# Expert phase of the routed FFN: hi and lo weights side by side, a wide product per term with a two-step combine, and the last softmax exponent on the Scalar engine

A Trainium2 kernel in raw Bass, reviewed for correctness before it was run.

## The reference

~~~python
import numpy as np
import jax
import jax.numpy as jnp
def _softmax(x, axis=-1):
    return jax.nn.softmax(x, axis=axis)
def _gelu(x):
    return jax.nn.gelu(x, approximate=True)
def _silu(x):
    return jax.nn.silu(x)
def _sigmoid(x):
    return jax.nn.sigmoid(x)
def _layernorm(x, axis=-1, eps=1e-05):
    m = jnp.mean(x, axis=axis, keepdims=True)
    v = jnp.var(x, axis=axis, keepdims=True)
    return (x - m) / jnp.sqrt(v + eps)
def _scatter_add(tgt, idx, src, axis=0):
    return tgt.at[idx].add(src)
def _segment_sum(src, seg, n):
    return jax.ops.segment_sum(src, seg, n)
kernel_name = 'mk_adj_ffn_d1_adj_r2_488191'
def setup_inputs(seed: int=0):
    np.random.seed(seed)
    _w = jnp.asarray
    def _rec_inputs():
        import jax
        import jax.numpy as jnp
        _gk = jax.random.key(seed)
        x = -0.0005207 + 1.001 * jax.random.normal(jax.random.fold_in(_gk, 1), (8192, 128), jnp.float32)
        _a = jax.random.bernoulli(jax.random.fold_in(_gk, 2), 0.000488281, (8192, 8192))
        _a = jnp.logical_or(_a, jnp.eye(8192, dtype=bool))
        _af = _a.astype(jnp.float32)
        _af = _af / jnp.maximum(_af.sum(-1, keepdims=True), 1.0)
        adj = _af
        return (x, adj)
    x, adj = _rec_inputs()
    def _L0_gnn_setup():
        import jax, jax.numpy as jnp
        import numpy as np
        N = 4096
        IN_DIM = 128
        OUT_DIM = 128
        key = jax.random.key(seed)
        k1, k2, k3 = jax.random.split(key, 3)
        features = jax.random.normal(k1, (N, IN_DIM), dtype=jnp.float32)
        A = jax.random.uniform(k2, (N, N), dtype=jnp.float32)
        A = A / jnp.sum(A, axis=-1, keepdims=True)
        weight = jax.random.normal(k3, (IN_DIM * 2, OUT_DIM), dtype=jnp.float32) * np.sqrt(6.0 / (IN_DIM * 2 + OUT_DIM))
        bias = jnp.zeros((OUT_DIM,), dtype=jnp.float32)
        return {'features': features, 'A': A, 'weight': weight, 'bias': bias}
    _L0_gnn_all = _L0_gnn_setup()
    _L0_gnn_in = {k: v for k, v in _L0_gnn_all.items() if k in ('weight', 'bias')}
    del _L0_gnn_all
    def _L0_ffn_setup():
        import jax, jax.numpy as jnp
        import numpy as np
        C = 128
        HID = 512
        E = 8
        TEMP = 1.0
        key = jax.random.key(seed)
        ks = jax.random.split(key, 7)
        x = jax.random.normal(ks[0], (8, 8192, C), dtype=jnp.float32)
        W1 = jax.random.normal(ks[1], (C, HID), dtype=jnp.float32) * 0.02
        b1 = jnp.zeros((HID,), dtype=jnp.float32)
        Wg = jax.random.normal(ks[2], (HID, E), dtype=jnp.float32) * 0.02
        bg = jnp.zeros((E,), dtype=jnp.float32)
        Wd = jax.random.normal(ks[3], (E, HID, C), dtype=jnp.float32) * 0.02
        bd = jnp.zeros((E, C), dtype=jnp.float32)
        return {'x': x, 'W1': W1, 'b1': b1, 'Wg': Wg, 'bg': bg, 'Wd': Wd, 'bd': bd}
    _L0_ffn_all = _L0_ffn_setup()
    _L0_ffn_in = {k: v for k, v in _L0_ffn_all.items() if k in ('W1', 'b1', 'Wg', 'bg', 'Wd', 'bd')}
    del _L0_ffn_all
    return {'x': x, 'adj': adj, 'L0_gnn_weight': _L0_gnn_in['weight'], 'L0_gnn_bias': _L0_gnn_in['bias'], 'L0_ffn_W1': _L0_ffn_in['W1'], 'L0_ffn_b1': _L0_ffn_in['b1'], 'L0_ffn_Wg': _L0_ffn_in['Wg'], 'L0_ffn_bg': _L0_ffn_in['bg'], 'L0_ffn_Wd': _L0_ffn_in['Wd'], 'L0_ffn_bd': _L0_ffn_in['bd']}
def reference(x, adj, L0_gnn_weight, L0_gnn_bias, L0_ffn_W1, L0_ffn_b1, L0_ffn_Wg, L0_ffn_bg, L0_ffn_Wd, L0_ffn_bd):
    import jax
    import jax.numpy as jnp
    def _L0_gnn_ref(features, A, weight, bias):
        import jax, jax.numpy as jnp
        import numpy as np
        N = 4096
        IN_DIM = 128
        OUT_DIM = 128
        agg_feats = jnp.matmul(A, features)
        cat_feats = jnp.concatenate([features, agg_feats], axis=-1)
        out = jnp.einsum('nd,df->nf', cat_feats, weight)
        return jax.nn.relu(out + bias)
    def _L0_ffn_ref(x, W1, b1, Wg, bg, Wd, bd):
        import jax, jax.numpy as jnp
        import numpy as np
        C = 128
        HID = 512
        E = 8
        TEMP = 1.0
        orig_shape = x.shape
        xf = x.reshape(-1, orig_shape[-1])
        H = jax.nn.gelu(xf @ W1 + b1, approximate=False)
        probs = jax.nn.softmax((H @ Wg + bg) / TEMP, axis=-1)
        assign = jnp.argmax(probs, axis=-1)
        out = jnp.zeros_like(xf)
        for e in range(Wd.shape[0]):
            y = H @ Wd[e] + bd[e]
            sel = (assign == e)[:, None]
            out = out + jnp.where(sel, probs[:, e:e + 1] * y, 0.0)
        return out.reshape(orig_shape)
    x = x + _L0_gnn_ref(_layernorm(x, axis=-1), adj, L0_gnn_weight, L0_gnn_bias)
    x = x + _L0_ffn_ref(_layernorm(x, axis=-1)[None], L0_ffn_W1, L0_ffn_b1, L0_ffn_Wg, L0_ffn_bg, L0_ffn_Wd, L0_ffn_bd)[0]
    return x
_drawn_inputs = setup_inputs
def setup_inputs(seed=0):
    import zlib
    import numpy as np
    out = dict(_drawn_inputs(seed))
    spreads = {'L0_gnn_bias': (0.0, 0.1),
     'L0_ffn_b1': (0.0, 0.8),
     'L0_ffn_bg': (0.0, 0.628),
     'L0_ffn_bd': (0.0, 0.8)}
    factors = {'L0_ffn_W1': 7.651, 'L0_ffn_Wg': 7.237, 'L0_ffn_Wd': 8.0}
    for name, (base, spread) in spreads.items():
        noise = np.random.default_rng([zlib.crc32(name.encode()), seed]).standard_normal(out[name].shape)
        drawn = base * np.exp(spread * noise) if base else spread * noise
        out[name] = jnp.asarray(drawn.astype(out[name].dtype))
    for name, factor in factors.items():
        out[name] = (out[name] * factor).astype(out[name].dtype)
    return out
~~~

## The kernel before

This version passed the check below.

Parts that the change does not touch are left out, as marked.

~~~python
from contextlib import ExitStack
import concourse.bass as bass
from concourse import mybir
F32 = mybir.dt.float32
F32R = mybir.dt.float32r
BF16 = mybir.dt.bfloat16
I32 = mybir.dt.int32
U32 = mybir.dt.uint32
ALU = mybir.AluOpType
ACT = mybir.ActivationFunctionType
AX_X = mybir.AxisListType.X
P = 128
N = 8192
D = 128
HID = 512
E = 8
BT = 4
BN = BT * P
NB = N // BN
KH = HID // P
G = 4
NC = N // P // G
RAW = 4
HC = 2
GH = G // HC
NH = NC * HC
HL = 4
XS = 4
REGION = N + P
ROW = D + 4
DUMMY = E * REGION
MAXT = N // P + E
assert MAXT % 12 == 0
PAIRS = MAXT // 2
EPS = 1e-5
RING = 6
C_ID, C_TRI, C_ONE = 0, P, 2 * P
C_IOTA = 3 * P
C_BASE = C_IOTA + E
C_HALF = C_BASE + E + 1
C_E = C_HALF + BT
C_P = C_E + BT * E
C_J = C_P + 1
C_ROW0 = C_J + MAXT
C_LEN = C_ROW0 + P
def kernel_body(nc, x, adj, w12, gnn_b, w1, b1, wg, bg, wd, bd, consts, tokens, out):
    with ExitStack() as ctx:
        def sb(name, shape, dt=F32, stack=ctx):
            return stack.enter_context(nc.sbuf_tensor(name, shape, dt))
        def sem(name):
            return ctx.enter_context(nc.semaphore(name))
        buckets = nc.dram_tensor("buckets", [DUMMY + P, ROW], F32, kind="Internal").ap()
        ps = ctx.enter_context(nc.psum_tensor("ps", [P, 8, 512], F32))
        AGG, TB, HB, GB, ZB = 0, 2, 3, 5, (6, 3)
# ... lines 55 to 104 left out
        one.close()
        two = ctx
        wdraw = sb("wdraw", [P, KH * E * D], F32, two)
        rows2 = sb("rows2", [P, RING, 2, ROW], F32, two)
        tail0 = sb("tail0", [P, 2, 2 * D], F32, two)
        nt = sb("nt", [P, E], F32, two)
        cnt = sb("cnt", [P, E], I32, two)
        cnt2 = sb("cnt2", [P, E], I32, two)
        end = sb("end", [P, E], F32, two)
        past = sb("past", [P, MAXT, E], F32, two)
        pastn = sb("pastn", [P, MAXT, E], F32, two)
        ej = sb("ej", [P, MAXT], F32, two)
        sj = sb("sj", [P, MAXT], F32, two)
        used = sb("used", [P, MAXT], F32, two)
        rj = sb("rj", [P, MAXT], F32, two)
        tab = sb("tab", [P, 2, MAXT], I32, two)
        fill = sb("fill", [P, (RAW * G * BN - KH * E * D - RING * 2 * ROW - 4 * D - 4 * E
                               - 2 * MAXT * E - 6 * MAXT)], F32, two)
        wdh = sb("wdh", [P, KH, E * D], F32R, two)
        wdl = sb("wdl", [P, KH, E * D], F32R, two)
        bdb = sb("bdb", [P, E * D], F32, two)
        xh2 = sb("xh2", [P, 2, 2 * P], F32R, two)
        xl2 = sb("xl2", [P, 2, 2 * P], F32R, two)
        hid2 = sb("hid2", [P, KH, 2 * P], F32, two)
        hh = sb("hh", [P, 2, KH, 2 * P], F32R, two)
        hl = sb("hl", [P, 2, KH, 2 * P], F32R, two)
        ids = sb("ids", [P, 2, 2], U32, two)
        bdh = sb("bdh", [P, E * D], F32R, two)
        bdl = sb("bdl", [P, E * D], F32R, two)
        pick0 = sb("pick0", [P, P], F32R, two)
        o2 = sb("o2", [P, 2, 2, D], F32, two)
        raw_in = [sem(f"raw_in{s}") for s in range(RAW)]
        xg_in = [sem(f"xg_in{s}") for s in range(XS)]
        cst_in, w12_in, gb_in, w1_in, w_in = sem("cst_in"), sem("w12_in"), sem("gb_in"), sem("w1_in"), sem("w_in")
        cast_done, w1h_done, w1l_done, pad_done = sem("cast_done"), sem("w1h_done"), sem("w1l_done"), sem("pad_done")
        hi_done, lo_done, part_done = sem("hi_done"), sem("lo_done"), sem("part_done")
        bn_done, parts_done, var_done = sem("bn_done"), sem("parts_done"), sem("var_done")
        ve_done, rs_done = sem("ve_done"), sem("rs_done")
        nm_done, xn_done, xnt_done = sem("nm_done"), sem("xn_done"), sem("xnt_done")
        turned_done, zu_done, zh_done, zl_done = sem("turned_done"), sem("zu_done"), sem("zh_done"), sem("zl_done")
        agt_done, ag_turned, pre_done, x2_done = sem("agt_done"), sem("ag_turned"), sem("pre_done"), sem("x2_done")
        xh_done, xl_done, h_done, gelu_done = sem("xh_done"), sem("xl_done"), sem("h_done"), sem("gelu_done")
        gate_done, lg_done, mx_done, df_done = sem("gate_done"), sem("lg_done"), sem("mx_done"), sem("df_done")
        ex_done, less_done, cand_done, first_done = sem("ex_done"), sem("less_done"), sem("cand_done"), sem("first_done")
        oh_done, sum_done, prob_done, count_done = sem("oh_done"), sem("sum_done"), sem("prob_done"), sem("count_done")
        at_done, pick_done, slotf_done, slot_done = sem("at_done"), sem("pick_done"), sem("slotf_done"), sem("slot_done")
        run_done, scattered = sem("run_done"), sem("scattered")
        padslot_done, padded, step_done, tab_done = sem("padslot_done"), sem("padded"), sem("step_done"), sem("tab_done")
        wd_in, bd_in, wdh_done, wdl_done = sem("wd_in"), sem("bd_in"), sem("wdh_done"), sem("wdl_done")
        rows_in = [sem(f"rows_in{s}") for s in range(RING)]
        n2_done, t2_done, xh2_done, xl2_done = sem("n2_done"), sem("t2_done"), sem("xh2_done"), sem("xl2_done")
        h2_done, gelu2_done, hh_done, hl_done = sem("h2_done"), sem("gelu2_done"), sem("hh_done"), sem("hl_done")
        y_done, out_done = sem("y_done"), sem("out_done")
        bdh_done, bdl_done, pick_in = sem("bdh_done"), sem("bdl_done"), sem("pick_in")
        o_done = [sem(f"o_done{s}") for s in range(RING)]
        stored = [sem("stored0"), sem("stored1")]
        def ln_index(q):
            return q + NC
        def pad_regions(eng, experts):
            for e in experts:
                r = eng.value_load(padslot[0:1, e:e + 1], min_val=0, max_val=DUMMY)
                eng.dma_start(buckets[bass.ds(r, P), :], padrows[:]).then_inc(padded, 16)
        block = ctx.enter_context(nc.Block())
        @block.sync
        def _(sp):
            def load_x(slot_, g, nth):
                sp.dma_start(xg[:, slot_, :], x[bass.ds(g * P, P), :]).then_inc(xg_in[slot_], 16)
            def load_chunk(b, c):
                if not (isinstance(b, int) and b == 0 and c < RAW):
                    sp.wait_ge(lo_done, b * NH + (c - RAW + 1) * HC)
                sp.dma_start(raw[:, c % RAW, :, :].rearrange("p h n -> p (h n)"), adj[bass.ds((b * NC + c) * P, P), :]).then_inc(raw_in[c % RAW], 16)
            load_x(0, 0, 0)
            sp.dma_start(cst[:], consts).then_inc(cst_in, 16)
# ... lines 178 to 206 left out
            sp.wait_ge(lo_done, NB * NH)
            sp.dma_start(wdraw[:], wd).then_inc(wd_in, 16)
            sp.wait_ge(part_done, NB * NH)
            sp.dma_start(bdb[:], bd.partition_broadcast(P)).then_inc(bd_in, 16)
            def load_rows(k, nth, i):
                for t in range(2):
                    r = sp.value_load(tab[0:1, 0, bass.ds(i * 2 + t, 1)], min_val=0, max_val=DUMMY)
                    sp.dma_start(rows2[:, k, t, :], buckets[bass.ds(r, P), :]).then_inc(rows_in[k], 16)
            sp.wait_ge(pad_done, 1)
            sp.wait_ge(padslot_done, 1)
# ... lines 217 to 227 left out
        def _(act):
            def split_hi(b, c):
                act.wait_ge(raw_in[c % RAW], (b * (NC // RAW) + c // RAW + 1) * 16)
                for h in range(HC):
                    j = c * HC + h
                    if not (isinstance(b, int) and b == 0 and j < HL):
                        act.wait_ge(part_done, b * NH + (j - HL + 1))
                    act.copy(hi[:, j % HL, :], raw[:, c % RAW, h, :]).then_inc(hi_done, 1)
            def start_apply(g):
                act.wait_ge(nm_done, g + 1)
                if g >= 2:
                    act.wait_ge(xnt_done, g - 1)
                for t in range(BT):
                    last = act.activation(xn[:, g % 2, t, :], xg[:, g % XS, t * D:(t + 1) * D], ACT.Identity,
                                          bias=nm[:, g % 2, t:t + 1], scale=rs[:, g % 2, t:t + 1])
                last.then_inc(xn_done, 1)
            def turned_copy(g):
                act.wait_ge(xnt_done, g + 1)
                if g >= 1:
                    act.wait_ge(zu_done, g)
                act.copy(turned[:], ps[:, TB, :]).then_inc(turned_done, 1)
            def z_hi(g):
                act.wait_ge(zu_done, g + 1)
# ... lines 251 to 275 left out
            act.wait_ge(w1_in, 16)
            act.copy(w1h[:], w1raw).then_inc(w1h_done, 1)
            act.wait_ge(w_in, 16 * 4)
            def aggregate_copy(q, s):
                act.wait_ge(part_done, q * NH + NH)
                act.copy(turned[:], ps[:, AGG + s, :]).then_inc(agt_done, 1)
            def ln_hi(q):
                act.wait_ge(xnt_done, ln_index(q) + 1)
                act.copy(xh[:], ps[:, TB, :]).then_inc(xh_done, 1)
            def gelu(q, h):
                act.wait_ge(h_done, q * KH + (h + 1))
                act.activation(hid[:, h, :], ps[:, HB + h % 2, :], ACT.Gelu, bias=b1c[:, h:h + 1]).then_inc(gelu_done, 1)
            def behind(q, s, c):
                if c == 1:
                    aggregate_copy(q, s)
                if c == 9:
                    ln_hi(q)
                if c == 12:
                    gelu(q, 0)
                    gelu(q, 1)
                if c == 14:
                    gelu(q, 2)
                    gelu(q, 3)
            def body(b, s):
                for c in range(NC):
                    behind(b - 1, 1 - s, c)
                    split_hi(b, c)
            body(1, 1)
            with act.Fori(1, NB // 2) as i:
                body(i * 2, 0)
                body(i * 2 + 1, 1)
            for c in range(NC):
                behind(NB - 1, (NB - 1) % 2, c)
            act.wait_ge(padslot_done, 1)
            pad_regions(act, range(E // 2, E))
            act.wait_ge(wd_in, 16)
            act.wait_ge(part_done, NB * NH)
            act.copy(wdh[:].rearrange("p k n -> p (k n)"), wdraw[:]).then_inc(wdh_done, 1)
            act.wait_ge(bd_in, 16)
            act.copy(bdh[:], bdb[:]).then_inc(bdh_done, 1)
            act.copy(pick0[:], cst[:, C_ROW0:C_ROW0 + P]).then_inc(pick_in, 1)
            def ln_hi2(i, s):
                act.wait_ge(t2_done, i + 1)
                act.copy(xh2[:, s, :], ps[:, T2B + s, 0:2 * P]).then_inc(xh2_done, 1)
            def hidden_hi(i, s):
                act.wait_ge(h2_done, i + 1)
                if not (isinstance(i, int) and i == 0):
                    act.wait_ge(hl_done, i)
                for h in range(KH):
                    act.activation(hid2[:, h, :], ps[:, H2B + 2 * s + h // 2, (h % 2) * 2 * P:(h % 2 + 1) * 2 * P],
                                   ACT.Gelu, bias=b1c[:, h:h + 1]).then_inc(gelu2_done, 1)
                act.wait_ge(gelu2_done, i * KH + KH)
                if not (isinstance(i, int) and i < 2):
                    act.wait_ge(y_done, i - 1)
                act.copy(hh[:, s, :, :], hid2[:]).then_inc(hh_done, 1)
            ln_hi2(0, 0)
            ln_hi2(1, 1)
            hidden_hi(0, 0)
# ... lines 334 to 344 left out
        def _(dve):
# ... lines 346 to 349 left out
            def split_lo(b, c):
                for h in range(HC):
                    j = c * HC + h
                    dve.wait_ge(hi_done, b * NH + (j + 1))
                    nc.vector.tensor_tensor(lo[:, j % HL, :], raw[:, c % RAW, h, :], hi[:, j % HL, :].bitcast(F32),
                                            ALU.subtract).then_inc(lo_done, 1)
            def ln_stats(n, tile, v=0):
                for t in range(BT):
                    last = nc.vector.bn_stats(st[:, t, :], tile(t))
                last.then_inc(bn_done, 1)
                dve.wait_ge(bn_done, n + 1)
                nc.vector.tensor_tensor(ms[:, v, :], st[:, :, 1], st[:, :, 4], ALU.add)
                nc.vector.tensor_tensor(md[:], st[:, :, 1], st[:, :, 4], ALU.subtract)
                nc.vector.tensor_tensor(vs[:], st[:, :, 2], st[:, :, 5], ALU.add).then_inc(parts_done, 1)
                dve.wait_ge(parts_done, n + 1)
                nc.vector.scalar_tensor_tensor(out=md[:], in0=md[:], scalar=0.25, in1=md[:],
                                               op0=ALU.mult, op1=ALU.mult)
                nc.vector.tensor_scalar(vs[:], vs[:], 1.0 / D, EPS, ALU.mult, ALU.add).then_inc(var_done, 1)
                dve.wait_ge(var_done, n + 1)
                nc.vector.tensor_tensor(ve[:], md[:], vs[:], ALU.add).then_inc(ve_done, 1)
            def ln_scalars(n, v=0):
                dve.wait_ge(rs_done, n + 1)
                nc.vector.scalar_tensor_tensor(out=nm[:, v, :], in0=ms[:, v, :], scalar=-0.5, in1=rs[:, v, :],
                                               op0=ALU.mult, op1=ALU.mult).then_inc(nm_done, 1)
            def ln_apply(n, tile):
                ln_scalars(n)
                dve.wait_ge(nm_done, n + 1)
                for t in range(BT):
                    last = nc.vector.tensor_scalar(xn[:, 0, t, :], tile(t), rs[:, 0, t:t + 1], nm[:, 0, t:t + 1],
                                                   ALU.mult, ALU.add)
                last.then_inc(xn_done, 1)
            def x_tile(g):
                return lambda t: xg[:, g % XS, t * D:(t + 1) * D]
# ... lines 383 to 385 left out
            def z_lo(g):
# ... lines 387 to 393 left out
                nc.vector.tensor_tensor(zl[:, sl].rearrange("p (t d) -> p t d", t=BT), zu[:, 1::2, :],
                                        zh[:, sl].bitcast(F32).rearrange("p (t d) -> p t d", t=BT),
                                        ALU.subtract).then_inc(zl_done, 1)
            start_stats(0)
            ln_scalars(0, 0)
# ... lines 399 to 414 left out
            dve.wait_ge(w1h_done, 1)
            nc.vector.tensor_tensor(w1l[:], w1raw, w1h[:].bitcast(F32), ALU.subtract).then_inc(w1l_done, 1)
            def residual(q, s):
                dve.wait_ge(ag_turned, q + 1)
                nc.vector.tensor_tensor(pre[:], ps[:, TB, :], u[:, bass.ds(q * BN, BN)], ALU.add).then_inc(pre_done, 1)
                if isinstance(q, int):
                    dve.wait_ge(xg_in[s], 16 * (NC // XS + q // 2 + 1))
# ... lines 422 to 424 left out
                nc.vector.scalar_tensor_tensor(out=rows[:, s, :, 0:D], in0=pre[:].rearrange("p (t d) -> p t d", t=BT),
                                               scalar=0.0, in1=xg[:, s, :].rearrange("p (t d) -> p t d", t=BT),
                                               op0=ALU.max, op1=ALU.add).then_inc(x2_done, 1)
            def x2_tile(s):
                return lambda t: rows[:, s, t, 0:D]
            def ln_lo(q, s):
                dve.wait_ge(xh_done, q + 1)
                nc.vector.tensor_tensor(xl[:], ps[:, TB, :], xh[:].bitcast(F32), ALU.subtract).then_inc(xl_done, 1)
            def row_scalars(q, s):
                nc.vector.tensor_copy(rows[:, s, :, D], rs[:, 0, :])
# ... lines 435 to 447 left out
            def route(r, s, c):
                four = ps[:, GB, 0:BT * E].rearrange("p (t e) -> p t e", t=BT)
                iota = cst[:, C_IOTA:C_IOTA + E].unsqueeze(1).to_broadcast([P, BT, E])
                if c == 0:
                    dve.wait_ge(w_in, 16 * 4)
                    dve.wait_ge(gate_done, r + 1)
                    nc.vector.tensor_tensor(lg[:], four, bgb[:].unsqueeze(1).to_broadcast([P, BT, E]),
                                            ALU.add).then_inc(lg_done, 1)
                if c == 1:
                    dve.wait_ge(lg_done, r + 1)
                    nc.vector.tensor_reduce(mx[:], lg[:], AX_X, ALU.max).then_inc(mx_done, 1)
                    dve.wait_ge(mx_done, r + 1)
                    nc.vector.tensor_tensor(df[:], lg[:], mx[:].unsqueeze(2).to_broadcast([P, BT, E]),
                                            ALU.subtract).then_inc(df_done, 1)
                if c == 2:
                    dve.wait_ge(df_done, r + 1)
                    nc.vector.tensor_scalar(cand[:], df[:], 0.0, float(E), ALU.is_lt, ALU.mult).then_inc(less_done, 1)
                    dve.wait_ge(less_done, r + 1)
                    nc.vector.tensor_tensor(cand[:], cand[:], iota, ALU.add).then_inc(cand_done, 1)
                    dve.wait_ge(cand_done, r + 1)
                    nc.vector.tensor_reduce(first[:], cand[:], AX_X, ALU.min).then_inc(first_done, 1)
                if c == 3:
                    dve.wait_ge(first_done, r + 1)
                    nc.vector.tensor_tensor(oh[:], iota, first[:].unsqueeze(2).to_broadcast([P, BT, E]),
                                            ALU.is_equal).then_inc(oh_done, 1)
                if c == 6:
                    dve.wait_ge(ex_done, r + 1)
                    nc.vector.tensor_reduce(sm[:], ex[:], AX_X, ALU.add).then_inc(sum_done, 1)
                    dve.wait_ge(sum_done, r + 1)
                    nc.vector.reciprocal(rows[:, s, :, D + 2], sm[:]).then_inc(prob_done, 1)
                if c == 8:
                    dve.wait_ge(count_done, r + 1)
                    nc.vector.tensor_tensor(place[:], four, run[:, 0:E].unsqueeze(1).to_broadcast([P, BT, E]),
                                            ALU.add).then_inc(at_done, 1)
                    nc.vector.tensor_copy(rows[:, s, :, D + 3].bitcast(I32), tok[:, bass.ds(r * BT, BT)])
                if c == 9:
                    dve.wait_ge(at_done, r + 1)
                    nc.vector.tensor_tensor(place[:], place[:], oh[:], ALU.mult).then_inc(pick_done, 1)
                    nc.vector.tensor_tensor(run[:, 0:E], run[:, 0:E], ps[:, GB, BT * E:(BT + 1) * E],
                                            ALU.add).then_inc(run_done, 1)
                    dve.wait_ge(pick_done, r + 1)
                    nc.vector.tensor_reduce(slotf[:], place[:], AX_X, ALU.add).then_inc(slotf_done, 1)
                    dve.wait_ge(slotf_done, r + 1)
                    nc.vector.tensor_copy(slot[:, s, :], slotf[:]).then_inc(slot_done, 1)
            def body(b, s, xcount, routed=True):
                for c in range(NC):
                    behind(b - 1, 1 - s, c, xcount)
# ... lines 495 to 509 left out
            steps = [0]
            def then(ins):
                ins.then_inc(step_done, 1)
                steps[0] += 1
                dve.wait_ge(step_done, steps[0])
            dve.wait_ge(lo_done, NB * NH)
            then(nc.vector.tensor_tensor(nt[:], run[:, 0:E], cst[:, C_BASE:C_BASE + E], ALU.subtract))
            then(nc.vector.tensor_scalar(cnt[:], nt[:], float(P - 1), None, ALU.add))
            then(nc.vector.tensor_scalar(cnt2[:], cnt[:], 7, None, ALU.arith_shift_right))
            then(nc.vector.tensor_copy(nt[:], cnt2[:]))
            then(nc.vector.tensor_copy(end[:, 0:1], nt[:, 0:1]))
            for e in range(1, E):
                then(nc.vector.tensor_tensor(end[:, e:e + 1], end[:, e - 1:e], nt[:, e:e + 1], ALU.add))
            js = cst[:, C_J:C_J + MAXT]
            then(nc.vector.tensor_tensor(past[:], js.unsqueeze(2).to_broadcast([P, MAXT, E]),
                                         end[:].unsqueeze(1).to_broadcast([P, MAXT, E]), ALU.is_ge))
            nc.vector.tensor_reduce(ej[:], past[:], AX_X, ALU.add)
            then(nc.vector.tensor_tensor(pastn[:], past[:], nt[:].unsqueeze(1).to_broadcast([P, MAXT, E]), ALU.mult))
            then(nc.vector.tensor_reduce(sj[:], pastn[:], AX_X, ALU.add))
            nc.vector.tensor_scalar(used[:], ej[:], float(E), float(P), ALU.is_lt, ALU.mult)
            then(nc.vector.tensor_tensor(sj[:], js, sj[:], ALU.subtract))
            then(nc.vector.tensor_tensor(sj[:], sj[:], used[:], ALU.mult))
            then(nc.vector.scalar_tensor_tensor(out=rj[:], in0=ej[:], scalar=float(REGION), in1=sj[:],
                                                op0=ALU.mult, op1=ALU.add))
            nc.vector.tensor_copy(tab[:, 0, :], rj[:])
            then(nc.vector.tensor_scalar(ej[:], ej[:], float(E - 1), float(D), ALU.min, ALU.mult))
            nc.vector.tensor_copy(tab[:, 1, :], ej[:]).then_inc(tab_done, 1)
            dve.wait_ge(wdh_done, 1)
            nc.vector.tensor_tensor(wdl[:].rearrange("p k n -> p (k n)"), wdraw[:],
                                    wdh[:].bitcast(F32).rearrange("p k n -> p (k n)"), ALU.subtract).then_inc(wdl_done, 1)
            def normalise2(i, k, rcount):
                dve.wait_ge(rows_in[k], rcount)
                if not (isinstance(i, int) and i < 2):
                    dve.wait_ge(t2_done, i - 1)
                for t in range(2):
                    last = nc.vector.tensor_scalar(tail0[:, k % 2, t * D:(t + 1) * D], rows2[:, k, t, 0:D],
                                                   rows2[:, k, t, D:D + 1], rows2[:, k, t, D + 1:D + 2],
                                                   ALU.mult, ALU.add)
                last.then_inc(n2_done, 1)
            def ln_lo2(i, s):
                dve.wait_ge(xh2_done, i + 1)
                nc.vector.tensor_tensor(xl2[:, s, :], ps[:, T2B + s, 0:2 * P], xh2[:, s, :].bitcast(F32),
                                        ALU.subtract).then_inc(xl2_done, 1)
            def hidden_lo(i, s):
                dve.wait_ge(hh_done, i + 1)
                nc.vector.tensor_tensor(hl[:, s, :, :], hid2[:], hh[:, s, :, :].bitcast(F32),
                                        ALU.subtract).then_inc(hl_done, 1)
            def combine(i, k, ocount):
                s = k % 2
                dve.wait_ge(y_done, i + 1)
                if ocount is not None:
                    dve.wait_ge(stored[s], ocount)
                for t in range(2):
                    last = nc.vector.scalar_tensor_tensor(out=o2[:, s, t, :], in0=ps[:, YB + s, t * D:(t + 1) * D],
                                                          scalar=rows2[:, k, t, D + 2:D + 3],
                                                          in1=rows2[:, k, t, 0:D], op0=ALU.mult, op1=ALU.add)
                last.then_inc(out_done, 1)
                nc.vector.tensor_copy(ids[:, s, :], rows2[:, k, :, D + 3].bitcast(U32)).then_inc(o_done[k], 1)
            dve.wait_ge(bdh_done, 1)
            nc.vector.tensor_tensor(bdl[:], bdb[:], bdh[:].bitcast(F32), ALU.subtract).then_inc(bdl_done, 1)
            normalise2(0, 0, 32)
            normalise2(1, 1, 32)
            ln_lo2(0, 0)
            normalise2(2, 2, 32)
            ln_lo2(1, 1)
            hidden_lo(0, 0)
            def steps2(i, r, k, c_ok=True, n_ok=True, t_ok=True, h_ok=True, ocount=None):
                if t_ok:
                    ln_lo2(i + 2, k % 2)
                if n_ok:
                    normalise2(i + 3, (k + 3) % RING, (r + (k + 3) // RING + 1) * 32)
                if c_ok:
                    combine(i - 1, (k - 1) % RING, ocount)
                if h_ok:
                    hidden_lo(i + 1, (k + 1) % 2)
            def o_count(r, k):
                return r * (32 * RING // 2) + 32 * ((k - 3) // 2 + 1)
            for k in range(RING):
# ... lines 588 to 598 left out
        def _(pool):
            def rstd(n, v=0):
                pool.wait_ge(ve_done, n + 1)
                nc.gpsimd.tensor_tensor(rs[:, v, :], ve[:], cst[:, C_HALF:C_HALF + BT], ALU.pow).then_inc(rs_done, 1)
            def exps(r):
                pool.wait_ge(df_done, r + 1)
                nc.gpsimd.tensor_tensor(ex[:].rearrange("p t e -> p (t e)"), cst[:, C_E:C_E + BT * E],
                                        df[:].rearrange("p t e -> p (t e)"), ALU.pow).then_inc(ex_done, 1)
            def scatter(r, s):
                pool.wait_ge(cst_in, 16)
                pool.wait_ge(slot_done, r + 1)
                pool.wait_ge(prob_done, r + 1)
                for t in range(BT):
                    nc.gpsimd.indirect_dma_start(
                        out=buckets, out_offset=bass.IndirectOffsetOnAxis(ap=slot[:, s, t:t + 1], axis=0),
                        in_=rows[:, s, t, :], in_offset=None).then_inc(scattered, 16)
            nc.gpsimd.memset(padrows[:, 0:D + 3], 0.0)
            nc.gpsimd.memset(padrows[:, D + 3:ROW].bitcast(I32), N).then_inc(pad_done, 1)
            pool.wait_ge(cst_in, 16)
            for g in range(NC):
                if g >= 2:
                    pool.wait_ge(xn_done, g - 1)
                rstd(g, g % 2)
            rstd(ln_index(0))
            with pool.Fori(1, NB // 2) as i:
                for s in range(2):
                    r = i * 2 + (s - 2)
                    exps(r)
                    rstd(ln_index(r + 1))
                    scatter(r, s)
            exps(NB - 2)
            rstd(ln_index(NB - 1))
            scatter(NB - 2, 0)
            exps(NB - 1)
            scatter(NB - 1, 1)
            def store(r, k):
                pool.wait_ge(cst_in, 16)
                pool.wait_ge(o_done[k], r)
                for t in range(2):
                    nc.gpsimd.indirect_dma_start(
                        out=out, out_offset=bass.IndirectOffsetOnAxis(
                            ap=ids[:, k % 2, t:t + 1], axis=0),
                        in_=o2[:, k % 2, t, :], in_offset=None,
                        bounds_check=N - 1, oob_is_err=False).then_inc(stored[k % 2], 16)
            with pool.Fori(1, PAIRS // RING + 1) as i:
                for k in range(RING):
                    store(i, k)
            pool.wait_ge(stored[0], 16 * PAIRS)
            pool.wait_ge(stored[1], 16 * PAIRS)
        @block.tensor
        def _(pe):
            def split_product(dst, ah, al, bh, bl, start, stop):
                nc.tensor.matmul(dst, ah, bh, start=start, stop=False)
                nc.tensor.matmul(dst, ah, bl, start=False, stop=False)
                return nc.tensor.matmul(dst, al, bh, start=False, stop=stop)
            def chunk(b, s, c):
                for j in range(c * HC, (c + 1) * HC):
                    pe.wait_ge(lo_done, b * NH + (j + 1))
                    for g in range(GH):
                        k = j * GH + g
                        zs, ns = slice(k * P, (k + 1) * P), slice(g * BN, (g + 1) * BN)
                        last = split_product(ps[:, AGG + s, :], zh[:, zs], zl[:, zs], hi[:, j % HL, ns],
                                             lo[:, j % HL, ns], start=(k == 0), stop=(k == G * NC - 1))
                    last.then_inc(part_done, 1)
            def turn_norm(n, v=0):
                pe.wait_ge(xn_done, n + 1)
                for t in range(BT):
                    last = nc.tensor.transpose(ps[:, TB, t * P:(t + 1) * P], xn[:, v, t, :], ident)
                last.then_inc(xnt_done, 1)
            def z_and_u(g):
                pe.wait_ge(turned_done, g + 1)
                if g >= 2:
                    pe.wait_ge(zl_done, g - 1)
                for t in range(BT):
                    last = nc.tensor.matmul(ps[:, ZB[g % 2] + t // 2, (t % 2) * 2 * D:(t % 2 + 1) * 2 * D],
                                            turned[:, t * P:(t + 1) * P], w12s[:], start=True, stop=True)
                last.then_inc(zu_done, 1)
            pe.wait_ge(cst_in, 16)
            turn_norm(0, 0)
# ... lines 678 to 692 left out
            def behind(q, s, c):
                if c == 2:
                    pe.wait_ge(agt_done, q + 1)
                    for t in range(BT):
                        last = nc.tensor.transpose(ps[:, TB, t * P:(t + 1) * P], turned[:, t * P:(t + 1) * P], ident)
                    last.then_inc(ag_turned, 1)
                if c == 7:
                    turn_norm(ln_index(q))
                if c in (10, 12):
                    for h in range(c - 10, c - 8):
                        pe.wait_ge(xl_done, q + 1)
                        if c == 12:
                            pe.wait_ge(gelu_done, q * KH + (h - 1))
                        hs = slice(h * P, (h + 1) * P)
                        split_product(ps[:, HB + h % 2, :], w1h[:, hs], w1l[:, hs], xh[:], xl[:],
                                      start=True, stop=True).then_inc(h_done, 1)
                if c == 14:
                    pe.wait_ge(w_in, 16 * 4)
                    pe.wait_ge(gelu_done, q * KH + KH)
                    for t in range(BT):
                        for h in range(KH):
                            last = nc.tensor.matmul(ps[:, GB, t * E:(t + 1) * E], hid[:, h, t * P:(t + 1) * P],
                                                    wgs[:, h, :], start=(h == 0), stop=(h == KH - 1))
                    last.then_inc(gate_done, 1)
            def count(r, c):
                if c == 5:
# ... lines 719 to 724 left out
                    for t in range(BT):
                        last = nc.tensor.matmul(ps[:, GB, BT * E:(BT + 1) * E], ones[:], oh[:, t, :],
                                                start=False, stop=(t == BT - 1), skip_group_check=True)
                    last.then_inc(count_done, 1)
            def body(b, s, counted=True):
                for c in range(NC):
                    behind(b - 1, 1 - s, c)
# ... lines 732 to 744 left out
            def turn2(i, s):
                pe.wait_ge(n2_done, i + 1)
                for t in range(2):
                    last = nc.tensor.transpose(ps[:, T2B + s, t * P:(t + 1) * P], tail0[:, s, t * D:(t + 1) * D], ident)
                last.then_inc(t2_done, 1)
            def hidden2(i, s):
                pe.wait_ge(xl2_done, i + 1)
                if not (isinstance(i, int) and i < 2):
                    pe.wait_ge(gelu2_done, i * KH - KH)
                for h in range(KH):
                    hs = slice(h * P, (h + 1) * P)
                    last = split_product(ps[:, H2B + 2 * s + h // 2, (h % 2) * 2 * P:(h % 2 + 1) * 2 * P],
                                         w1h[:, hs], w1l[:, hs], xh2[:, s, :], xl2[:, s, :], start=True, stop=True)
                last.then_inc(h2_done, 1)
            def expert(i, s, es):
                pe.wait_ge(hl_done, i + 1)
                if not (isinstance(i, int) and i < 2):
                    pe.wait_ge(out_done, i - 1)
                for t in range(2):
                    e = es[t]
                    dst = ps[:, YB + s, t * D:(t + 1) * D]
                    for k in range(KH):
                        ts = slice(t * P, (t + 1) * P)
                        split_product(dst, hh[:, s, k, ts], hl[:, s, k, ts], wdh[:, k, bass.ds(e, D)],
                                      wdl[:, k, bass.ds(e, D)], start=(k == 0), stop=False)
                    nc.tensor.matmul(dst, pick0[:], bdh[:, bass.ds(e, D)], start=False, stop=False)
                    last = nc.tensor.matmul(dst, pick0[:], bdl[:, bass.ds(e, D)], start=False, stop=True)
                last.then_inc(y_done, 1)
            pe.wait_ge(gelu_done, NB * KH)
            pe.wait_ge(run_done, NB)
            turn2(0, 0)
            turn2(1, 1)
            hidden2(0, 0)
            pe.wait_ge(xl2_done, 1)
            turn2(2, 0)
            hidden2(1, 1)
            def experts_of(i, n=2):
                _, es = nc.values_load_multi_w_load_instructions(
                    tab[0:1, 1, bass.ds(i * 2, 2 * n)], engines=[mybir.EngineType.PE], min_val=0, max_val=(E - 1) * D,
                    skip_runtime_bounds_check_because="the table holds min(e, E - 1) * D, e a sum of comparisons")
                return es
            def steps2(i, s, es, t_ok=True, h_ok=True):
                expert(i, s, es)
                if h_ok:
                    hidden2(i + 2, s)
                if t_ok:
                    pe.wait_ge(xl2_done, i + 2)
                    turn2(i + 3, 1 - s)
            pe.wait_ge(wdl_done, 1)
            pe.wait_ge(bdl_done, 1)
            pe.wait_ge(tab_done, 1)
            es = experts_of(0)
            steps2(0, 0, es[0:2])
            steps2(1, 1, es[2:4])
            with pe.Fori(1, PAIRS // 2 - 2) as i:
                es = experts_of(i * 2)
                steps2(i * 2, 0, es[0:2])
                steps2(i * 2 + 1, 1, es[2:4])
# ... lines 803 to 821 left out
def kernel(**inputs):
# ... lines 823 to 843 left out
    args = [nc.dram_tensor(f"in_{k}", v.shape, mybir.dt.from_np(v.dtype), kind="ExternalInput").ap()
# ... lines 845 to 847 left out
    out = nc.dram_tensor("out", (N, D), F32, kind="ExternalOutput").ap()
# ... lines 849 to 852 left out
~~~

## The change

The expert products split fp32 values into a high and a low float32r part. The change stores both parts of each expert's weights and bias next to each other, so that one 256-column matmul of the high activations makes both partial products, and one 128-column matmul adds the low-activation term to the upper half. The Vector engine then folds the two halves into the residual in two fused multiply-adds. The last block's exponent also moves from GpSimd to the otherwise idle Scalar engine, to shorten the path into the expert phase.

~~~diff
--- before.py
+++ after.py
@@ -119,19 +119,18 @@
         rj = sb("rj", [P, MAXT], F32, two)
         tab = sb("tab", [P, 2, MAXT], I32, two)
         fill = sb("fill", [P, (RAW * G * BN - KH * E * D - RING * 2 * ROW - 4 * D - 4 * E
                                - 2 * MAXT * E - 6 * MAXT)], F32, two)
-        wdh = sb("wdh", [P, KH, E * D], F32R, two)
-        wdl = sb("wdl", [P, KH, E * D], F32R, two)
+        wd2 = sb("wd2", [P, KH * E, 2, D], F32R, two)
         bdb = sb("bdb", [P, E * D], F32, two)
         xh2 = sb("xh2", [P, 2, 2 * P], F32R, two)
         xl2 = sb("xl2", [P, 2, 2 * P], F32R, two)
         hid2 = sb("hid2", [P, KH, 2 * P], F32, two)
         hh = sb("hh", [P, 2, KH, 2 * P], F32R, two)
         hl = sb("hl", [P, 2, KH, 2 * P], F32R, two)
         ids = sb("ids", [P, 2, 2], U32, two)
-        bdh = sb("bdh", [P, E * D], F32R, two)
-        bdl = sb("bdl", [P, E * D], F32R, two)
+        bd2 = sb("bd2", [P, E, 2, D], F32R, two)
+        oh2 = sb("oh2", [P, 2, D], F32, two)
         pick0 = sb("pick0", [P, P], F32R, two)
         o2 = sb("o2", [P, 2, 2, D], F32, two)
         raw_in = [sem(f"raw_in{s}") for s in range(RAW)]
         xg_in = [sem(f"xg_in{s}") for s in range(XS)]
@@ -153,9 +152,9 @@
         wd_in, bd_in, wdh_done, wdl_done = sem("wd_in"), sem("bd_in"), sem("wdh_done"), sem("wdl_done")
         rows_in = [sem(f"rows_in{s}") for s in range(RING)]
         n2_done, t2_done, xh2_done, xl2_done = sem("n2_done"), sem("t2_done"), sem("xh2_done"), sem("xl2_done")
         h2_done, gelu2_done, hh_done, hl_done = sem("h2_done"), sem("gelu2_done"), sem("hh_done"), sem("hl_done")
-        y_done, out_done = sem("y_done"), sem("out_done")
+        y_done, half_done, out_done = sem("y_done"), sem("half_done"), sem("out_done")
         bdh_done, bdl_done, pick_in = sem("bdh_done"), sem("bdl_done"), sem("pick_in")
         o_done = [sem(f"o_done{s}") for s in range(RING)]
         stored = [sem("stored0"), sem("stored1")]
         def ln_index(q):
@@ -305,15 +304,17 @@
                 body(i * 2, 0)
                 body(i * 2 + 1, 1)
             for c in range(NC):
                 behind(NB - 1, (NB - 1) % 2, c)
+            act.wait_ge(df_done, NB)
+            act.activation(ex[:], df[:], ACT.Exp).then_inc(ex_done, 1)
             act.wait_ge(padslot_done, 1)
             pad_regions(act, range(E // 2, E))
             act.wait_ge(wd_in, 16)
             act.wait_ge(part_done, NB * NH)
-            act.copy(wdh[:].rearrange("p k n -> p (k n)"), wdraw[:]).then_inc(wdh_done, 1)
+            act.copy(wd2[:, :, 0, :], wdraw[:].rearrange("p (k d) -> p k d", d=D)).then_inc(wdh_done, 1)
             act.wait_ge(bd_in, 16)
-            act.copy(bdh[:], bdb[:]).then_inc(bdh_done, 1)
+            act.copy(bd2[:, :, 0, :], bdb[:].rearrange("p (e d) -> p e d", d=D)).then_inc(bdh_done, 1)
             act.copy(pick0[:], cst[:, C_ROW0:C_ROW0 + P]).then_inc(pick_in, 1)
             def ln_hi2(i, s):
                 act.wait_ge(t2_done, i + 1)
                 act.copy(xh2[:, s, :], ps[:, T2B + s, 0:2 * P]).then_inc(xh2_done, 1)
@@ -531,13 +532,13 @@
             then(nc.vector.tensor_tensor(sj[:], sj[:], used[:], ALU.mult))
             then(nc.vector.scalar_tensor_tensor(out=rj[:], in0=ej[:], scalar=float(REGION), in1=sj[:],
                                                 op0=ALU.mult, op1=ALU.add))
             nc.vector.tensor_copy(tab[:, 0, :], rj[:])
-            then(nc.vector.tensor_scalar(ej[:], ej[:], float(E - 1), float(D), ALU.min, ALU.mult))
+            then(nc.vector.tensor_scalar(ej[:], ej[:], float(E - 1), float(2 * D), ALU.min, ALU.mult))
             nc.vector.tensor_copy(tab[:, 1, :], ej[:]).then_inc(tab_done, 1)
             dve.wait_ge(wdh_done, 1)
-            nc.vector.tensor_tensor(wdl[:].rearrange("p k n -> p (k n)"), wdraw[:],
-                                    wdh[:].bitcast(F32).rearrange("p k n -> p (k n)"), ALU.subtract).then_inc(wdl_done, 1)
+            nc.vector.tensor_tensor(wd2[:, :, 1, :], wdraw[:].rearrange("p (k d) -> p k d", d=D),
+                                    wd2[:, :, 0, :].bitcast(F32), ALU.subtract).then_inc(wdl_done, 1)
             def normalise2(i, k, rcount):
                 dve.wait_ge(rows_in[k], rcount)
                 if not (isinstance(i, int) and i < 2):
                     dve.wait_ge(t2_done, i - 1)
@@ -559,15 +560,23 @@
                 dve.wait_ge(y_done, i + 1)
                 if ocount is not None:
                     dve.wait_ge(stored[s], ocount)
                 for t in range(2):
-                    last = nc.vector.scalar_tensor_tensor(out=o2[:, s, t, :], in0=ps[:, YB + s, t * D:(t + 1) * D],
+                    last = nc.vector.scalar_tensor_tensor(out=oh2[:, t, :], in0=ps[:, YB + s, t * 2 * D:t * 2 * D + D],
                                                           scalar=rows2[:, k, t, D + 2:D + 3],
                                                           in1=rows2[:, k, t, 0:D], op0=ALU.mult, op1=ALU.add)
+                last.then_inc(half_done, 1)
+                dve.wait_ge(half_done, i + 1)
+                for t in range(2):
+                    last = nc.vector.scalar_tensor_tensor(out=o2[:, s, t, :],
+                                                          in0=ps[:, YB + s, t * 2 * D + D:(t + 1) * 2 * D],
+                                                          scalar=rows2[:, k, t, D + 2:D + 3],
+                                                          in1=oh2[:, t, :], op0=ALU.mult, op1=ALU.add)
                 last.then_inc(out_done, 1)
                 nc.vector.tensor_copy(ids[:, s, :], rows2[:, k, :, D + 3].bitcast(U32)).then_inc(o_done[k], 1)
             dve.wait_ge(bdh_done, 1)
-            nc.vector.tensor_tensor(bdl[:], bdb[:], bdh[:].bitcast(F32), ALU.subtract).then_inc(bdl_done, 1)
+            nc.vector.tensor_tensor(bd2[:, :, 1, :], bdb[:].rearrange("p (e d) -> p e d", d=D),
+                                    bd2[:, :, 0, :].bitcast(F32), ALU.subtract).then_inc(bdl_done, 1)
             normalise2(0, 0, 32)
             normalise2(1, 1, 32)
             ln_lo2(0, 0)
             normalise2(2, 2, 32)
@@ -628,9 +637,8 @@
                     scatter(r, s)
             exps(NB - 2)
             rstd(ln_index(NB - 1))
             scatter(NB - 2, 0)
-            exps(NB - 1)
             scatter(NB - 1, 1)
             def store(r, k):
                 pool.wait_ge(cst_in, 16)
                 pool.wait_ge(o_done[k], r)
@@ -761,15 +769,17 @@
                 if not (isinstance(i, int) and i < 2):
                     pe.wait_ge(out_done, i - 1)
                 for t in range(2):
                     e = es[t]
-                    dst = ps[:, YB + s, t * D:(t + 1) * D]
+                    both = ps[:, YB + s, t * 2 * D:(t + 1) * 2 * D]
+                    upper = ps[:, YB + s, t * 2 * D:t * 2 * D + D]
+                    ts = slice(t * P, (t + 1) * P)
                     for k in range(KH):
-                        ts = slice(t * P, (t + 1) * P)
-                        split_product(dst, hh[:, s, k, ts], hl[:, s, k, ts], wdh[:, k, bass.ds(e, D)],
-                                      wdl[:, k, bass.ds(e, D)], start=(k == 0), stop=False)
-                    nc.tensor.matmul(dst, pick0[:], bdh[:, bass.ds(e, D)], start=False, stop=False)
-                    last = nc.tensor.matmul(dst, pick0[:], bdl[:, bass.ds(e, D)], start=False, stop=True)
+                        wk = wd2[:, k * E:(k + 1) * E, :, :].rearrange("p e h d -> p (e h d)")
+                        nc.tensor.matmul(both, hh[:, s, k, ts], wk[:, bass.ds(e, 2 * D)], start=(k == 0), stop=False)
+                        nc.tensor.matmul(upper, hl[:, s, k, ts], wk[:, bass.ds(e, D)], start=False, stop=False)
+                    last = nc.tensor.matmul(both, pick0[:], bd2[:].rearrange("p e h d -> p (e h d)")[:, bass.ds(e, 2 * D)],
+                                            start=False, stop=True)
                 last.then_inc(y_done, 1)
             pe.wait_ge(gelu_done, NB * KH)
             pe.wait_ge(run_done, NB)
             turn2(0, 0)
@@ -779,10 +789,10 @@
             turn2(2, 0)
             hidden2(1, 1)
             def experts_of(i, n=2):
                 _, es = nc.values_load_multi_w_load_instructions(
-                    tab[0:1, 1, bass.ds(i * 2, 2 * n)], engines=[mybir.EngineType.PE], min_val=0, max_val=(E - 1) * D,
-                    skip_runtime_bounds_check_because="the table holds min(e, E - 1) * D, e a sum of comparisons")
+                    tab[0:1, 1, bass.ds(i * 2, 2 * n)], engines=[mybir.EngineType.PE], min_val=0, max_val=(E - 1) * 2 * D,
+                    skip_runtime_bounds_check_because="the table holds min(e, E - 1) * 2 * D, e a sum of comparisons")
                 return es
             def steps2(i, s, es, t_ok=True, h_ok=True):
                 expert(i, s, es)
                 if h_ok:
~~~

## The check

The check is the build for the chip, then a run in the instruction-level simulator with its race detector on. The run must end, and the outputs must be finite and agree with the reference within bounds. The ways it can end:

A. it passes
B. a data race: two accesses to the same memory (SBUF, PSUM or DRAM) that nothing orders, a PSUM bank conflict among them
C. a semaphore race: a wait that different increments can meet, or an increment or clear that is not ordered with a wait and can change what the wait sees
D. deadlock or hang: instructions wait on each other for ever, whether the build finds the cycle, the simulator stops, or the run times out
E. NaN or inf turns up in an output or on the way
F. wrong values: finite, but they differ from the reference by more than the check allows
G. a read of memory that was never written or still holds another tile's data, or an access out of bounds
H. the build refuses the kernel: no space, an operand or instruction that the hardware rules do not allow, or a check of the builder such as low-precision accumulation
I. the chip stops the program with an error

## The review, before the run

**Expert PSUM groups.** `both` covers columns t·256 to t·256+255, so t = 0 and 1 fill exactly one 512-column bank `YB + s`. The tail already needs 2 (`T2B`) + 4 (`H2B`) + 2 (`YB`) banks. The `T2B` and `YB` ranges both started at column 0 before, so they were distinct banks and the wider output meets no neighbour. At k = 0, `start` on `both` overwrites all 256 columns and sets their bits. `upper` then adds with `start=False` onto set bits. The start for t = 1 clears the bank's bits, as the PSUM page of the Trainium skill says, but t = 0 is already closed and its data stay. The last `both` carries `stop=True` over the whole region, `upper` included.

**Algebra.** The upper half is hh·wh + hl·wh + bh, and the lower half is hh·wl + bl. `combine` reads t·256..+127 and t·256+128..+255 with the same probability, so the sum equals the old three-product result up to fp32 rounding.

**Indices.** `wdraw` is (k e d), so `"p (k d) -> p k d"` gives row k·E+e, and `wk` takes E rows of 256. The table holds min(e,7)·256, at most 1792, and 1792+256 = 2048 is the width of `wk` and of flattened `bd2`. `rj` is computed from `ej` before `ej` is scaled, so row addresses do not change.

**Weight ordering.** ACT writes half 0 and increments `wdh_done`/`bdh_done`. DVE waits, then writes half 1. PE waits for `wdl_done` and `bdl_done`. This chain is unchanged.

**SBUF.** `wd2` and `bd2` take exactly the space of the pairs they replace. `oh2` adds 1 KiB and moves `pick0` and `o2` up. The reused area beneath appears to be main-loop operands, and ACT waits `part_done, NB * NH` before writing `pick0`. The first-phase allocations are not shown, so this is inference.

**Last exponent.** GpSimd now increments `ex_done` NB-1 times and ACT once. ACT waits `df_done, NB`. DVE issues that increment in route(NB-1), after route(NB-2) at c = 6 waited for `ex_done` ≥ NB-1 and reduced `ex`. The two incrementers are therefore ordered, and so is the overwrite of `ex`. `xn_done` already changes incrementing engine in the same way.

There is no cycle. Before its df step DVE needs gate_done(NB-1), and ACT's gelus for that come earlier in ACT's program. It needs nothing from ACT's later `pad_regions` or weight copies. GpSimd's final scatter still waits for `slot_done` and `prob_done`, and `prob_done` follows `ex_done` = NB. `Exp` with the default bias is a plain activation; Exp of df is the old e^df.

**combine.** Each of the 36 pairs increments `half_done` once and waits for i+1, the same expression as `y_done`, so the read of `oh2` follows its write. `out_done` moves to the second pass, so PE's `out_done, i - 1` covers both reads of the bank. `o_done` still follows the last use of `rows2`. `o2` is written after the `stored[s]` wait.

**Least trusted place.** `oh2` has one buffer. combine(i+1) writes it after combine(i)'s second pass read it, and no semaphore wait proves that read complete: `y_done` for i+1 only implies `out_done` ≥ i, which is combine(i-1). What orders it is DVE program order, with the `ids` copy, `hidden_lo`, `ln_lo2` and `normalise2` in between. The Vector queue is strict FIFO and the hazard is write-after-read. The skill's VectorE page warns of same-engine read-after-write, which `half_done` covers. A detector stricter than the engine could still object.

**Residual risks.** The group check might reject a partial-width accumulate, and the hidden allocations leave a little doubt over space.

A 0.80, B 0.08, C 0.02, D 0.02, E 0.01, F 0.03, G 0.01, H 0.03, I 0.00

Forecast: A

## The result

The version failed with a data race.

~~~text
RaceCondition: Single-core race (core 0)
WRITE(oh2) without proper synchronization with prior op READ(oh2) which is DVE instruction #1329, but this WRITE is only synchronized with DVE instructions through #1328.
Prior Instruction I-3108 : DVE TensorScalarPtr wait:S[half_done]>=1 out=[dt.float32@o2_set:[[512, 128], [1, 128]]] in=[dt.float32@ps_set+3200:[[4096, 128], [1, 128]], dt.float32@rows2_set+130:[[1584, 128], [1, 1]], dt.float32@oh2_set:[[256, 128], [1, 128]]] op0=AluOpType.mult reverse0=False op1=AluOpType.add reverse1=False apply_transpose=False is_tensor_scalar_addr=False is_scalar_tensor_tensor=True is_tensor_tensor_scan=False negate_second_output=False 
Current Instruction I-3120 : DVE TensorScalarPtr wait:S[y_done]>=2 out=[dt.float32@oh2_set:[[256, 128], [1, 128]]] in=[dt.float32@ps_set+3584:[[4096, 128], [1, 128]], dt.float32@rows2_set+394:[[1584, 128], [1, 1]], dt.float32@rows2_set+264:[[1584, 128], [1, 128]]] op0=AluOpType.mult reverse0=False op1=AluOpType.add reverse1=False apply_transpose=False is_tensor_scalar_addr=False is_scalar_tensor_tensor=True is_tensor_tensor_scan=False negate_second_output=False 
~~~

## The repair

A later version passed the same check. Against the failing version:

~~~diff
--- before.py
+++ after.py
@@ -123,19 +123,19 @@
         wd2 = sb("wd2", [P, KH * E, 2, D], F32R, two)
         bdb = sb("bdb", [P, E * D], F32, two)
         xh2 = sb("xh2", [P, 2, 2 * P], F32R, two)
         xl2 = sb("xl2", [P, 2, 2 * P], F32R, two)
         hid2 = sb("hid2", [P, KH, 2 * P], F32, two)
         hh = sb("hh", [P, 2, KH, 2 * P], F32R, two)
         hl = sb("hl", [P, 2, KH, 2 * P], F32R, two)
         ids = sb("ids", [P, 2, 2], U32, two)
         bd2 = sb("bd2", [P, E, 2, D], F32R, two)
-        oh2 = sb("oh2", [P, 2, D], F32, two)
+        half2 = sb("half2", [P, 2, 2, D], F32, two)
         pick0 = sb("pick0", [P, P], F32R, two)
         o2 = sb("o2", [P, 2, 2, D], F32, two)
         raw_in = [sem(f"raw_in{s}") for s in range(RAW)]
         xg_in = [sem(f"xg_in{s}") for s in range(XS)]
         cst_in, w12_in, gb_in, w1_in, w_in = sem("cst_in"), sem("w12_in"), sem("gb_in"), sem("w1_in"), sem("w_in")
         cast_done, w1h_done, w1l_done, pad_done = sem("cast_done"), sem("w1h_done"), sem("w1l_done"), sem("pad_done")
         hi_done, lo_done, part_done = sem("hi_done"), sem("lo_done"), sem("part_done")
         bn_done, parts_done, var_done = sem("bn_done"), sem("parts_done"), sem("var_done")
         ve_done, rs_done = sem("ve_done"), sem("rs_done")
@@ -555,28 +555,28 @@
                 dve.wait_ge(hh_done, i + 1)
                 nc.vector.tensor_tensor(hl[:, s, :, :], hid2[:], hh[:, s, :, :].bitcast(F32),
                                         ALU.subtract).then_inc(hl_done, 1)
             def combine(i, k, ocount):
                 s = k % 2
                 dve.wait_ge(y_done, i + 1)
                 if ocount is not None:
                     dve.wait_ge(stored[s], ocount)
                 for t in range(2):
-                    last = nc.vector.scalar_tensor_tensor(out=oh2[:, t, :], in0=ps[:, YB + s, t * 2 * D:t * 2 * D + D],
+                    last = nc.vector.scalar_tensor_tensor(out=half2[:, s, t, :], in0=ps[:, YB + s, t * 2 * D:t * 2 * D + D],
                                                           scalar=rows2[:, k, t, D + 2:D + 3],
                                                           in1=rows2[:, k, t, 0:D], op0=ALU.mult, op1=ALU.add)
                 last.then_inc(half_done, 1)
                 dve.wait_ge(half_done, i + 1)
                 for t in range(2):
                     last = nc.vector.scalar_tensor_tensor(out=o2[:, s, t, :],
                                                           in0=ps[:, YB + s, t * 2 * D + D:(t + 1) * 2 * D],
                                                           scalar=rows2[:, k, t, D + 2:D + 3],
-                                                          in1=oh2[:, t, :], op0=ALU.mult, op1=ALU.add)
+                                                          in1=half2[:, s, t, :], op0=ALU.mult, op1=ALU.add)
                 last.then_inc(out_done, 1)
                 nc.vector.tensor_copy(ids[:, s, :], rows2[:, k, :, D + 3].bitcast(U32)).then_inc(o_done[k], 1)
             dve.wait_ge(bdh_done, 1)
             nc.vector.tensor_tensor(bd2[:, :, 1, :], bdb[:].rearrange("p (e d) -> p e d", d=D),
                                     bd2[:, :, 0, :].bitcast(F32), ALU.subtract).then_inc(bdl_done, 1)
             normalise2(0, 0, 32)
             normalise2(1, 1, 32)
             ln_lo2(0, 0)
             normalise2(2, 2, 32)
~~~

## Why

**The fault.** The new intermediate `oh2 = sb("oh2", [P, 2, D], F32, two)` has a slot for each `t` but none for the trip parity `s`. Every `combine` writes it with `out=oh2[:, t, :]` in its first pass and reads it with `in1=oh2[:, t, :]` in its second. No completed wait orders one trip's reads before the next trip's writes.

**Reading the message.** The prior instruction waits `half_done>=1` and reads `ps_set+3200`, which is 6·512 + 128. Its scalar is at `rows2_set+130`. That is the second pass of `combine(0)`, t = 0.

The current instruction waits `y_done>=2`, reads `ps_set+3584` = 7·512, and takes its scalar at 394 = 264 + 130. That is the first pass of `combine(1)`, t = 0. Both touch the start of `oh2`.

**Why only through #1328.** In `combine(0)`, the t = 1 instruction of the first pass carries `last.then_inc(half_done, 1)`, and DVE then waits for it. The next DVE instruction is the flagged read, #1329, so #1328 is by code order that t = 1 instruction. The read's own completion is first signalled by `last.then_inc(out_done, 1)` on the following instruction. DVE never waits on `out_done` in the code shown.

**No indirect order either.**
- `y_done` = 2 comes from `expert(1)`. It waits `hl_done` ≥ 2 and skips the `out_done` wait because i < 2. By the order inside DVE's `steps2`, `hidden_lo(1)` precedes `combine(0)`.
- Between the two combines, `hidden_lo(2)`, `ln_lo2(4)` and `normalise2(5, …)` wait on `hh_done`, `xh2_done`, `t2_done` and `rows_in`. The chains behind these in the code shown lead back to DVE work earlier than #1329.
- In later trips, `expert(i)` waits `out_done, i - 1`. So `y_done` ≥ i+1 proves `combine(i-2)` finished, never `combine(i-1)`. By the code shown, the gap recurs on each later trip.

**The repair.** Three lines do the work: the declaration `half2 = sb("half2", [P, 2, 2, D], F32, two)`, the write `out=half2[:, s, t, :]` and the read `in1=half2[:, s, t, :]`. Since s = k % 2 alternates, `combine(i)` now reuses the slot that `combine(i-2)` read.

PE waits for that combine's `out_done` before `expert(i)`, and DVE waits for `expert(i)`'s `y_done`. The increment sits on the t = 1 read, which follows the t = 0 read on the same engine. Trips 0 and 1 each get a fresh slot.

This is a cure: the reuse distance now matches an ordering that the kernel already had. The extra 1 KiB per partition fits, since the later version passed the build. A wait such as `dve.wait_ge(out_done, i)` before the first pass should also order one buffer, at the price of one more wait (not run).

**What has nothing to do with it.** The repair leaves `wd2`, `bd2`, the 256-column matmuls, the table scaled by `2 * D` and the last exponent on ACT as they were, and the check passed with them. `half_done` also stays: it orders the read of the intermediate after its write within one trip.

**Not settled.** The message names one race, so the later trips and the t = 1 slot are reasoned from the code.

## On a chip

Probably only the checker objects, but nothing shown settles it. The Trainium skill's PSUM page describes the VectorE queue as strict FIFO, and by code order several DVE instructions lie between the read and the overwrite. The stale results that its VectorE page measures are reads after writes, not this write after a read.

## The review in hindsight

The review found the place and the missing order. It wrote "`oh2` has one buffer" and "no semaphore wait proves that read complete", and its count that `y_done` reaches only `combine(i-1)` when `combine(i+1)` writes was correct.

The wrong step was the next one: "What orders it is DVE program order". It assumed, without checking, that the race detector accepts issue order on one engine as order. It even allowed that "A detector stricter than the engine could still object", and then gave B 0.08.

The code around it spoke against that assumption. `then` waits for `step_done` after each chained DVE instruction, and `dve.wait_ge(half_done, i + 1)` is itself a wait of DVE on DVE. On ACT, `hid2` is a single buffer that the same engine writes and reads. It is rewritten only after `act.wait_ge(hl_done, i)`, which implies that ACT's own `hh` copy of the previous trip is complete.

The neighbours `o2`, `ids`, `hh`, `hl`, `xh2` and `xl2` all carry an `s` slot. `oh2` alone had one slot and no completed wait, so the review's own count should have made B the forecast.

## What to carry to other kernels

When a change adds a scratch buffer inside a pipelined loop of hand-synchronised code, find the completed semaphore wait that proves the last trip's read done before the next trip's write. This holds even when one engine does both, since the detector here did not take program order for it. Count how many trips back the existing waits reach. If they reach no nearer than trip i-2, the buffer needs at least two slots, a wait of its own or, where one engine does both, an explicit drain.
